# A change to a kernel

A Trainium2 kernel in raw Bass. Each change is traced through the code before it is run; then its result is given, and at the end why.

## The inputs

From the reference program:

~~~python
kernel_name = 'mk_adj_resnorm_d2_adj_64_b86e5b'
_drawn_inputs = setup_inputs
def setup_inputs(seed: int = 0):
    np.random.seed(seed)
    _w = jnp.asarray
    def _rec_inputs():
        import jax
        import jax.numpy as jnp
        _gk = jax.random.key(seed)
        x = -9.806e-05 + 1 * jax.random.normal(jax.random.fold_in(_gk, 1), (8192, 64), jnp.float32)
        _a = jax.random.bernoulli(jax.random.fold_in(_gk, 2), 0.00195312, (8192, 8192))
        adj = _a.astype(jnp.int32)
        return x, adj
    x, adj = _rec_inputs()
    def _L0_gnn_setup():
        import jax, jax.numpy as jnp
        import numpy as np
        ALPHA = 0.2
        NEG_BIG = -9000000000000000.0
        key = jax.random.key(seed)
        k1, k2, k3, k4, k5 = jax.random.split(key, 5)
        N, M, F_in, F_out = (8192, 8192, 64, 64)
        item_embs = jax.random.normal(k1, (N, F_in), dtype=jnp.float32)
        entity_embs = jax.random.normal(k2, (M, F_in), dtype=jnp.float32)
        adj = jax.random.randint(k3, (N, M), 0, 2, dtype=jnp.int32)
        W = jax.random.normal(k4, (F_in, F_out), dtype=jnp.float32)
        a = jax.random.normal(k5, (2 * F_out, 1), dtype=jnp.float32)
        return {'item_embs': item_embs, 'entity_embs': entity_embs, 'adj': adj, 'W': W, 'a': a}
    _L0_gnn_all = _L0_gnn_setup()
    _L0_gnn_in = {k: v for k, v in _L0_gnn_all.items() if k in ('entity_embs', 'W', 'a', )}
    del _L0_gnn_all
    def _L1_gnn_setup():
        import jax, jax.numpy as jnp
        import numpy as np
        N = 20000
        F = 64
        O = 64
        key = jax.random.key(seed)
        k1, k2, k3 = jax.random.split(key, 3)
        x = jax.random.normal(k1, (N, F), dtype=jnp.float32)
        adj = jax.random.randint(k2, (N, N), 0, 2, dtype=jnp.int32)
        stdv = float(np.sqrt(6.0 / (2 * F + O)))
        weight = jax.random.uniform(k3, (2 * F, O), dtype=jnp.float32, minval=-stdv, maxval=stdv)
        bias = jnp.zeros((O,), dtype=jnp.float32)
        return {'x': x, 'adj': adj, 'weight': weight, 'bias': bias}
    _L1_gnn_all = _L1_gnn_setup()
    _L1_gnn_in = {k: v for k, v in _L1_gnn_all.items() if k in ('weight', 'bias', )}
    del _L1_gnn_all
    return {
        "x": x,
        "adj": adj,
        "L0_gnn_entity_embs": _L0_gnn_in["entity_embs"],
        "L0_gnn_W": _L0_gnn_in["W"],
        "L0_gnn_a": _L0_gnn_in["a"],
        "L1_gnn_weight": _L1_gnn_in["weight"],
        "L1_gnn_bias": _L1_gnn_in["bias"],
    }
def setup_inputs(seed=0):
    import zlib
    import numpy as np
    out = dict(_drawn_inputs(seed))
    spreads = {'L1_gnn_bias': (0.0, 0.1)}
    factors = {}
    for name, (base, spread) in spreads.items():
        noise = np.random.default_rng([zlib.crc32(name.encode()), seed]).standard_normal(out[name].shape)
        drawn = base * np.exp(spread * noise) if base else spread * noise
        out[name] = jnp.asarray(drawn.astype(out[name].dtype))
    for name, factor in factors.items():
        out[name] = (out[name] * factor).astype(out[name].dtype)
    return out
~~~

## The kernel

This version passes the check below. Parts that the changes do not touch are left out, as marked.

~~~python
from contextlib import ExitStack
import concourse.bass as bass
from concourse import mybir
F32 = mybir.dt.float32
BF16 = mybir.dt.bfloat16
F16 = mybir.dt.float16
I16 = mybir.dt.int16
I32 = mybir.dt.int32
FP8 = mybir.dt.float8e4
ALU = mybir.AluOpType
ACT = mybir.ActivationFunctionType
AX = mybir.AxisListType
RMAX = bass.bass_isa.ReduceOp.max
P = 128
N = 8192
F = 64
IB = 1024
BLOCKS = N // IB
IT = IB // P
TILES = N // P
J = 125
JT = 66
JLAST = N - (JT - 1) * J
PAIR = 2
PW = PAIR * IB
BP = JT // PAIR
TOTAL = BLOCKS * BP
RING = 24
SLOTS = 6
ESLOTS = 4
SPREAD = 9
SPLIT = 112
WARM = 10
LEAD = 21
PROBS = 4
GROUP = 3
GROUPS = BP // GROUP
FE = F + 1
XW = 2 * F + 2
XU = 2 * F + 1
HALF = 512
HT = HALF // P
QUART = IB // 4
COL = 32
BIG = float(2 ** 30)
SLOPE = 0.2
REST = 1.0 - SLOPE
CODES = 8000.0
CODE0 = 130.0
NONE2 = 0x3F803F80
LO = 2048.0
EPS = 1e-5
VEC_EVERY = 6
UNITS = [(0, k0, k1) for k0, k1 in ((0, 6), (6, 13), (13, 22), (22, BP))]
UNITS += [(b, k0, k1) for b in range(1, BLOCKS) for k0, k1 in ((0, 17), (17, BP))]
U = len(UNITS)
TURN_BEST, TURN_PARTS, TAKE_ROWS = (6, 18), (4, 21), (3, 21)
def first_pair(u):
    return UNITS[u][0] * BP + UNITS[u][1]
def pairs_of(u):
    return UNITS[u][2] - UNITS[u][1]
def opens(u):
    return UNITS[u][1] == 0
def closes(u):
    return UNITS[u][2] == BP
def ahead(u):
    return 1 <= u <= 3
def by_vector(g):
    return False
def vector_relus(g):
    return sum(by_vector(n) for n in range(g + 1))
def scalar_relus(g):
    return g + 1 - vector_relus(g)
def tiles_ready(b):
    return JT if b == BLOCKS - 1 else (b + 1) * IB // J
def gnn_program(nc, x_t, adj_t, ent_t, w_t, a_col, wt1, bias1, out):
    s_row = nc.dram_tensor("s_row", (TILES, P), F32, kind="Internal").ap()
    edges = nc.dram_tensor("edges", (TOTAL, P, PW // 2), I16, kind="Internal").ap()
    x16_d = nc.dram_tensor("x16_d", (N, XW), F16, kind="Internal").ap()
    x1_d = nc.dram_tensor("x1_d", (BLOCKS, P, IT * F), F32, kind="Internal").ap()
    ctx = ExitStack()
    with ctx:
        def sb(name, shape, dt):
            return ctx.enter_context(nc.sbuf_tensor(name, shape, dt))
        def sem(name):
            return ctx.enter_context(nc.semaphore(name))
# ... lines 87 to 89 left out
        prob = sb("prob", [P, PROBS, IB], F32)
# ... lines 91 to 100 left out
        ident = sb("ident", [P, P], F32)
# ... lines 102 to 114 left out
        mom = sb("mom", [P, 8, IT], F32)
# ... lines 116 to 118 left out
        denT = sb("denT", [P, QUART], F32)
        acc0 = sb("acc0", [P, IT, FE], F32)
        xblk = sb("xblk", [P, IT, F], F32)
        ya = sb("ya", [P, IT, F], F32)
        yb = sb("yb", [P, IT, F], F32)
        x16 = sb("x16", [P, IT, XW], F16)
        wt_s = sb("wt_s", [P, F], F32)
        bias_s = sb("bias_s", [P, F], F32)
        w_s = sb("w_s", [F, F], F32)
        a_s = sb("a_s", [F, 2], F32)
        a_bc = accT[0:F, 0:2 * P].rearrange("p (k m) -> p k m", k=2)
        tmp = off[0:J, 11 * PW:11 * PW + 2 * JT * F].bitcast(F32).rearrange("p (t f) -> p t f", f=F)
        edge2 = [off[:, v * (GROUP * PW // 2):(v + 1) * (GROUP * PW // 2)].bitcast(FP8)
                 for v in range(GROUPS)]
        x16_all = adjb[:, :, :].rearrange("p a b -> p (a b)")[0:J, 0:JT * XW].bitcast(F16)\
            .rearrange("p (t w) -> p t w", t=JT)
        agg = ent[:, 0:19, :].rearrange("p a b -> p (a b)")[:, 0:9 * XU].rearrange("p (t w) -> p t w", t=9)
        nx = prob[:, 0, :].rearrange("p (t w) -> p t w", t=IT)
        nxT = prob[:, 1, :]
        ps = ctx.enter_context(nc.psum_tensor("ps", [P, 8, HALF], F32))
        score = [ps[:, 2 * n:2 * n + 2, :].rearrange("p a b -> p (a b)") for n in range(2)]
        turn = ps[:, 6:8, :].rearrange("p a (t w) -> p (a t) w", w=P)
        turn_b = ps[:, 6, :].bitcast(BF16).rearrange("p (t w) -> p t w", w=P)
        turn_r = ps[0:3, 6, :].bitcast(BF16)
        turn_s = ps[0:IT, 6, 0:P]
        turn_f = turn[:, HT:2 * HT, :].rearrange("p t (h f) -> p h t f", h=2)
        turn_d = turn[:, 0:2, :].rearrange("p q (r w) -> p r q w", r=4)[:, :, :, 0]
        agg_ps = [ps[:, 3 * n:3 * n + 3, 0:3 * XU] for n in range(2)]
        ld_ent = sem("ld_ent")
        xs_ld = [sem(f"xs_ld{k}") for k in range(2)]
        ld_w = sem("ld_w")
        ld_1 = sem("ld_1")
# ... lines 151 to 160 left out
        split_step = sem("split_step")
# ... lines 162 to 178 left out
        rowst_in = sem("rowst_in")
# ... lines 180 to 189 left out
        evac_step = sem("evac_step")
# ... lines 191 to 197 left out
        x16_in = sem("x16_in")
        x16_st = sem("x16_st")
        x1_st = sem("x1_st")
        e2_ld = [sem(f"e2_ld{v}") for v in range(GROUPS)]
        x2_clear = sem("x2_clear")
        x2_ld = [sem(f"x2_ld{b}") for b in range(BLOCKS)]
        e2_used = sem("e2_used")
        agg_free = sem("agg_free")
        nx_ld = sem("nx_ld")
        nx_in = sem("nx_in")
        nx_x_in = sem("nx_x_in")
        nx_T = sem("nx_T")
        nxT_in = sem("nxT_in")
        y_ps = sem("y_ps")
        fin_step = sem("fin_step")
        out_in = sem("out_in")
        out_st = sem("out_st")
        block = ctx.enter_context(nc.Block())
        def whole(ap):
            return ap.rearrange("a p n -> (a p) n")
        def over_f(ap):
            return ap.unsqueeze(2).to_broadcast([P, IT, F])
        def over_t(ap):
            return ap.unsqueeze(1).to_broadcast([P, IT, F])
        def feat(acc):
            return acc[:, :, 0:F].rearrange("p (h t) f -> p h t f", h=2)
        def dens(acc):
            return acc[:, :, F:FE].rearrange("p (r q) o -> p r (q o)", r=4)
        def slot(q):
            return (q % RING) * PW
        def slot_runs(u):
            q0, n = first_pair(u), pairs_of(u)
            head = min(n, RING - q0 % RING)
            runs = []
            for q, m in ((q0, head), (q0 + head, n - head)):
                for k in range(0, m, SPREAD):
                    runs.append((slot(q + k), min(SPREAD, m - k) * PAIR))
            return runs
        def rows_due(u):
            return 16 * sum(len(slot_runs(v)) for v in range(u + 1))
        def last_tile(u):
            return (first_pair(u) + pairs_of(u)) * PAIR
        def edge_load(sp, b, v):
            sp.dma_start(edge2[v].bitcast(I16).rearrange("p (k n) -> p k n", k=GROUP),
                         edges[bass.ds(b * BP + v * GROUP, GROUP)]
                         .rearrange("k p n -> p k n")).then_inc(e2_ld[v], 16)
        @block.sync
        def _(sp):
            def load_xs(b):
                if b >= 2:
                    sp.wait_ge(s_in, b - 1)
                sp.dma_start(xs[:, b % 2, :, :].rearrange("p t f -> p (t f)"),
                             x_t.rearrange("p (b n) -> b p n", b=BLOCKS)[b]).then_inc(xs_ld[b % 2], 16)
            sp.dma_start(w_s[:], w_t).then_inc(ld_w, 16)
            sp.dma_start(a_s[:], a_col).then_inc(ld_w, 16)
            load_xs(0)
            sp.dma_start(ent[:], ent_t.rearrange("p (t f) -> p t f", f=F)).then_inc(ld_ent, 16)
            load_xs(1)
            sp.dma_start(wt_s[:], wt1).then_inc(ld_1, 16)
            sp.dma_start(bias_s[:], bias1.to_broadcast([P, F])).then_inc(ld_1, 16)
            def load_s(b):
                sp.wait_ge(srows_in, b + 1)
                sp.dma_start(s_row[b * IT:(b + 1) * IT], s_rows[:, :]).then_inc(srow_out, 16)
                sp.wait_ge(srow_out, 16 * (b + 1))
                sp.dma_start(s_bc[:, b % 2, :], s_row.rearrange("(b t) p -> b (t p)", b=BLOCKS)[b:b + 1]
                             .to_broadcast([P, IB])).then_inc(sbc_ld[b % 2], 16)
            def load_x(b):
                sp.dma_start(xblk[:].rearrange("p t f -> p (t f)"),
                             x_t.rearrange("p (b n) -> b p n", b=BLOCKS)[b]).then_inc(xblk_ld, 16)
            def store_x1(b):
                sp.wait_ge(x16_in, b + 1)
                sp.dma_start(x16_d[b * IB:(b + 1) * IB].rearrange("(t p) w -> p t w", p=P), x16[:, :, :])\
                  .then_inc(x16_st, 16)
                sp.dma_start(x1_d[b], ya[:, :, :].rearrange("p t f -> p (t f)")).then_inc(x1_st, 16)
            load_s(0)
            load_s(1)
            load_x(0)
            for u in range(U):
                b = UNITS[u][0]
                if opens(u) and b >= 2:
                    store_x1(b - 2)
                    load_x(b - 1)
                if opens(u) and b and b + 1 < BLOCKS:
                    load_xs(b + 1)
                if closes(u) and b >= 1 and b + 1 < BLOCKS:
                    sp.wait_ge(sums_in, last_tile(u - 2))
                    load_s(b + 1)
            for v in range(GROUPS):
                sp.wait_ge(score_in, (TOTAL - RING + (3 * (v + 1) + 1) // 2) * PAIR)
                for k in range(ESLOTS):
                    sp.wait_ge(edge_st[k], 16 * (TOTAL // ESLOTS))
                edge_load(sp, 0, v)
            store_x1(BLOCKS - 2)
            load_x(BLOCKS - 1)
            sp.wait_ge(x2_clear, 1)
            for b in range(BLOCKS):
                if b == BLOCKS - 1:
                    store_x1(b)
                sp.wait_ge(x16_st, 16 * (b + 1))
                t0, t1 = tiles_ready(b - 1) if b else 0, min(tiles_ready(b), JT - 1)
                for p0, p1 in ((0, SPLIT), (SPLIT, J)):
                    sp.dma_start(x16_all[p0:p1, t0:t1, :],
                                 x16_d[t0 * J:t1 * J].rearrange("(t p) w -> p t w", p=J)[p0:p1]).then_inc(x2_ld[b], 16)
            sp.dma_start(x16_all[0:JLAST, JT - 1, :], x16_d[(JT - 1) * J:N]).then_inc(x2_ld[BLOCKS - 1], 16)
            with sp.Fori(1, BLOCKS) as b:
                for v in range(GROUPS):
                    sp.wait_ge(e2_used, (b - 1) * GROUPS + (v + 1))
                    edge_load(sp, b, v)
        @block.gpsimd
        def _(pool):
            pool.memset(ident[:], 0.0).then_inc(pool_c, 1)
            pool.memset(half[:], -0.5).then_inc(pool_c, 1)
            pool.wait_ge(pool_c, 2)
            pool.affine_select(out=ident[:], in_=ident[:], compare_op=ALU.not_equal, fill=1.0, base=0,
                               pattern=[[-1, P]], channel_multiplier=1).then_inc(pool_c, 1)
            def load_adj(q):
                pool.dma_start(adjb[:, q % SLOTS, :], adj_t[q]).then_inc(adj_ld[q % SLOTS], 16)
            def power(b):
                pool.wait_ge(var_in, b + 1)
                pool.tensor_tensor(mom[:, 7, :], mom[:, 6, :], half[:, :], ALU.pow).then_inc(var_out, 1)
            pool.wait_ge(ld_ent, 16)
            load_adj(0)
# ... lines 320 to 324 left out
            def place_rows(u):
                pool.wait_ge(rowst_in, u + 1)
                for at, n in slot_runs(u):
                    pool.dma_start(off[J:P, at:at + n * IB].rearrange("k (t i) -> k t i", i=IB),
                                   rowst[:, :].unsqueeze(1).to_broadcast([3, n, IB])).then_inc(rows_ld, 16)
# ... lines 330 to 347 left out
        def _(dve):
            V = nc.vector
            at = [0]
            def link(ins, sem_, base=0):
                at[0] += 1
                ins.then_inc(sem_, 1)
                dve.wait_ge(sem_, base + at[0])
            def clear_best(b):
                V.memset(best[:].bitcast(I32), NONE2).then_inc(best_clear, 1)
                dve.wait_ge(best_clear, b + 1)
# ... lines 358 to 366 left out
            dve.wait_ge(pool_c, 3)
            V.tensor_copy(ident16[:], ident[:]).then_inc(prep, 1)
            link(V.memset(negrow[:, J:P], 0.0), prep, 1)
            link(V.tensor_scalar(negrow[0:J, 0:J], ident[0:J, 0:J], -BIG, None, ALU.mult), prep, 1)
            V.memset(x16[:, :, 2 * F:2 * F + 1], 1.0).then_inc(prep, 1)
            V.memset(x16[:, :, 2 * F + 1:XW], 0.0).then_inc(prep, 1)
            clear_best(0)
            dve.wait_ge(prep, 11)
            at[0] = 11
            dve.wait_ge(wa_ps, 1)
            V.tensor_copy(wa[:], ps[:, 6, 0:2 * F].rearrange("p (k f) -> p k f", k=2)).then_inc(wa_in, 1)
            dve.wait_ge(wa_in, 1)
            def item_logits(b):
                dve.wait_ge(xs_ld[b % 2], b // 2 * 16 + 16)
                x_b = xs[:, b % 2, :, :]
                V.tensor_tensor(x_b, x_b, wa[:, 0, :].unsqueeze(1).to_broadcast([P, IT, F]), ALU.mult)\
                    .then_inc(s_step, 1)
                dve.wait_ge(s_step, b + 1)
                V.tensor_reduce(s_col[:, b * IT:(b + 1) * IT], x_b, AX.X, ALU.add).then_inc(s_in, 1)
            item_logits(0)
            dve.wait_ge(ld_ent, 16)
# ... lines 388 to 390 left out
            link(V.tensor_reduce(small[0:J, 8:9], t_lo[0:J], AX.X, ALU.min), prep)
            V.tensor_scalar(small[0:J, 1:2], small[0:J, 8:9], -1.0, None, ALU.mult).then_inc(range_in, 1)
            dve.wait_ge(range_out, 1)
            link(V.tensor_tensor(small[:, 4:5], small[:, 2:3], small[:, 3:4], ALU.add), prep)
# ... lines 395 to 403 left out
            link(V.tensor_scalar(t_hi[0:J], t_lo[0:J], REST, None, ALU.mult), prep)
            V.tensor_scalar(t_lo[0:J], t_lo[0:J], SLOPE, None, ALU.mult).then_inc(t_in, 1)
            item_logits(1)
            def sweep(q):
# ... lines 408 to 415 left out
                if q >= ESLOTS:
                    dve.wait_ge(edge_st[q % ESLOTS], q // ESLOTS * 16)
                V.tensor_scalar(edge[:, q % ESLOTS, :], a, 1.0, None, ALU.is_equal).then_inc(edge_in, 1)
                dve.wait_ge(off_in, (q + 1) * PAIR)
                if q:
                    dve.wait_ge(best_up, q)
                V.tensor_tensor(best[0:J], best[0:J], off[0:J, s:s + PW], ALU.min).then_inc(best_up, 1)
            def vector_relu(g):
                b, jt = divmod(g, JT)
                dve.wait_ge(sbc_ld[b % 2], b // 2 * 16 + 16)
                dve.wait_ge(prob_in, g - 1)
                V.tensor_scalar(score[g % 2][0:J], s_bc[0:J, b % 2, :], t_hi[0:J, jt:jt + 1], 0.0,
                                ALU.add, ALU.max).then_inc(vrelu_in, 1)
            def relus_behind(q):
                for g in range((q - LEAD) * PAIR, (q - LEAD + 1) * PAIR):
                    if by_vector(g):
                        vector_relu(g)
            STATS = 8
            def close_best(u):
                b = UNITS[u][0]
                dve.wait_ge(best_up, first_pair(u) + pairs_of(u))
                V.tensor_tensor(best16[0:J, :], best[0:J, 0:IB], best[0:J, IB:PW], ALU.min).then_inc(best_in, 1)
                if closes(u) and b + 1 < BLOCKS:
                    dve.wait_ge(best_in, u + 1)
                    clear_best(b + 1)
            def stats(u):
                at[0] = 0
                b = UNITS[u][0]
                def step(ins):
                    link(ins, stat_step, u * STATS)
                if u == 0:
                    dve.wait_ge(mean_ps, 1)
                    V.tensor_reduce(mean_e[:], ps[:, 7, :].rearrange("p (t f) -> p f t", f=F),
                                    AX.X, ALU.add).then_inc(mean_step, 1)
                    dve.wait_ge(mean_step, 1)
                    V.tensor_scalar(mean_e[:], mean_e[:], 1.0 / N, None, ALU.mult).then_inc(mean_step, 1)
                    dve.wait_ge(s_in, 1)
                dve.wait_ge(best_T, u + 1)
# ... lines 454 to 464 left out
                step(V.tensor_copy(parts[:, :, 1], stat[:, 4, :]))
                V.tensor_tensor(parts[:, :, 2], stat[:, 4, :], parts[:, :, 1], ALU.subtract).then_inc(parts_in, 1)
                if not opens(u):
                    V.tensor_tensor(shift[:, u % 2, :], maxes[:, (u - 1) % 2, :], maxes[:, u % 2, :],
                                    ALU.subtract).then_inc(shift_in, 1)
                assert at[0] == STATS
            EVAC = 2
            def evac(u):
                at[0] = 0
                def step(ins):
                    link(ins, evac_step, EVAC * u)
                if opens(u):
                    dve.wait_ge(acc_T, u + 1)
                    step(V.tensor_copy(feat(acc0), turn_f))
                    step(V.tensor_copy(dens(acc0), turn_d))
                    return
                dve.wait_ge(decay_in, sum(not opens(v) for v in range(u + 1)))
                V.tensor_tensor(acc0[:, :, :], acc0[:, :, :],
                                decay[:, u % 2, :].unsqueeze(2).to_broadcast([P, IT, FE]), ALU.mult)\
                    .then_inc(evac_in, 1)
                dve.wait_ge(evac_in, sum(not opens(v) for v in range(u + 1)))
                dve.wait_ge(acc_T, u + 1)
                step(V.tensor_tensor(feat(acc0), turn_f, feat(acc0), ALU.add))
                step(V.tensor_tensor(dens(acc0), turn_d, dens(acc0), ALU.add))
            EPI = 14
            def weigh(b):
                at[0] = 0
                def step(ins):
                    link(ins, epi_step, b * EPI)
# ... lines 494 to 504 left out
                step(V.tensor_tensor(ya[:], ya[:], xblk[:], ALU.add))
                V.tensor_scalar(yb[:], ya[:], 0.0, None, ALU.min).then_inc(elu_in, 1)
            def norm(step, b):
                step(V.tensor_reduce(mom[:, 3, :], ya[:], AX.X, ALU.add))
                step(V.tensor_scalar(mom[:, 4, :], mom[:, 3, :], 1.0 / F, None, ALU.mult))
                step(V.tensor_tensor(ya[:], ya[:], over_f(mom[:, 4, :]), ALU.subtract))
                step(V.tensor_tensor(yb[:], ya[:], ya[:], ALU.mult))
                step(V.tensor_reduce(mom[:, 5, :], yb[:], AX.X, ALU.add))
                V.tensor_scalar(mom[:, 6, :], mom[:, 5, :], 1.0 / F, EPS, ALU.mult, ALU.add).then_inc(var_in, 1)
            def add_elu(b):
                at[0] = 7
                def step(ins):
                    link(ins, epi_step, b * EPI)
                dve.wait_ge(elu_out, b + 1)
                step(V.scalar_tensor_tensor(ya[:], ya[:], 0.0, yb[:], ALU.max, ALU.add))
                step(V.scalar_tensor_tensor(ya[:], ya[:], -1.0, xblk[:], ALU.add, ALU.add))
                norm(step, b)
                assert at[0] == EPI
            def split_x1(b):
                dve.wait_ge(var_out, b + 1)
                V.tensor_tensor(ya[:], ya[:], over_f(mom[:, 7, :]), ALU.mult).then_inc(split_step, 1)
                dve.wait_ge(split_step, b * 3 + 1)
                V.tensor_copy(x16[:, :, 0:F], ya[:]).then_inc(split_step, 1)
                dve.wait_ge(split_step, b * 3 + 2)
                V.tensor_tensor(yb[:], ya[:], x16[:, :, 0:F], ALU.subtract).then_inc(split_step, 1)
                dve.wait_ge(split_step, b * 3 + 3)
                V.tensor_scalar(x16[:, :, F:2 * F], yb[:], LO, None, ALU.mult).then_inc(x16_in, 1)
            for u in range(U):
                q0, n = first_pair(u), pairs_of(u)
                b = UNITS[u][0]
                for k in range(n):
                    if opens(u) and b >= 2 and k == 8:
                        item_logits(b)
                    sweep(q0 + k)
                    relus_behind(q0 + k)
                    if k == 0 and ahead(u - 1):
                        stats(u - 1)
                    if u >= 3 and closes(u - 3):
                        if k == 4:
                            add_elu(b - 2)
                        if k == 6:
                            split_x1(b - 2)
                    if u >= 2 and k == n - 3:
                        evac(u - 2)
                        if closes(u - 2):
                            weigh(b - 1)
                close_best(u)
                if not ahead(u):
                    stats(u)
            V.memset(x16_all[:, JT - 1, :], 0.0).then_inc(x2_clear, 1)
            last = BLOCKS - 1
            for k in range(LEAD):
                relus_behind(TOTAL + k)
                if k == 3:
                    add_elu(last - 1)
                if k == 5:
                    split_x1(last - 1)
                if k == 8:
                    evac(U - 2)
            dve.wait_ge(prob_in, BLOCKS * JT)
            V.memset(agg_ps[0], 0.0).then_inc(agg_free, 1)
            evac(U - 1)
            weigh(last)
            dve.wait_ge(acc_in, U)
            V.memset(agg_ps[1], 0.0).then_inc(agg_free, 1)
            add_elu(last)
            split_x1(last)
            FIN = 10
            def layer1_end(b, n, first=False):
                at[0] = 0
                def step(ins):
                    link(ins, fin_step, b * FIN)
                dve.wait_ge(e2_used, (b + 1) * GROUPS)
                step(V.tensor_copy(agg.rearrange("p (a t) w -> p a (t w)", a=3), agg_ps[n]))
                step(V.reciprocal(mom[:, 0, :], agg[:, 0:IT, 2 * F:XU].rearrange("p t o -> p (t o)")))
                if first:
                    dve.wait_ge(x1_st, 16 * BLOCKS)
                else:
                    dve.wait_ge(out_st, b * 16)
                step(V.scalar_tensor_tensor(ya[:], agg[:, 0:IT, F:2 * F], 1.0 / LO, agg[:, 0:IT, 0:F],
                                            ALU.mult, ALU.add))
                V.tensor_tensor(nx[:, :, 0:F], ya[:], over_f(mom[:, 0, :]), ALU.mult).then_inc(nx_in, 1)
                V.memset(agg_ps[n], 0.0).then_inc(agg_free, 1)
                dve.wait_ge(nx_ld, b * 16 + 16)
                step(V.tensor_tensor(yb[:], xblk[:], over_t(bias_s[:]), ALU.add))
                dve.wait_ge(y_ps, b + 1)
                step(V.tensor_tensor(ya[:], ps[:, 6, :].rearrange("p (t f) -> p t f", f=F), yb[:], ALU.add))
                norm(step, b + BLOCKS)
                dve.wait_ge(var_out, b + (BLOCKS + 1))
                V.tensor_tensor(ya[:], ya[:], over_f(mom[:, 7, :]), ALU.mult).then_inc(out_in, 1)
                assert at[0] == FIN
            dve.wait_ge(ld_1, 32)
            layer1_end(0, 0, True)
            layer1_end(1, 1)
            with dve.Fori(1, BLOCKS // 2) as two:
                for n in range(2):
                    layer1_end(two * 2 + n, n)
        @block.scalar
        def _(act):
            A = nc.scalar
            def relu(g):
                if by_vector(g):
                    return
                b, jt = divmod(g, JT)
                if jt == 0:
                    act.wait_ge(sbc_ld[b % 2], b // 2 * 16 + 16)
                if g >= 2:
                    act.wait_ge(prob_in, g - 1)
                A.activation(score[g % 2][0:J], s_bc[0:J, b % 2, :], ACT.Relu,
                             bias=t_hi[0:J, jt:jt + 1]).then_inc(relu_in, 1)
            def exp(g):
                act.wait_ge(score_in, g + 1)
                if g >= PROBS:
                    act.wait_ge(sums_in, g - PROBS + 1)
                jt = g % JT
                A.activation(prob[0:J, g % PROBS, :], score[g % 2][0:J], ACT.Exp,
                             bias=t_lo[0:J, jt:jt + 1]).then_inc(prob_in, 1)
            def take_sums(u):
                act.wait_ge(sums_in, last_tile(u))
                if u:
                    act.wait_ge(acc_T, u)
                A.copy(accT[:, :], ps[:, 4, :])
                A.copy(denT[:, :], ps[:, 5, 0:QUART]).then_inc(acc_in, 1)
            def take_rows(u):
                act.wait_ge(parts_T, u + 1)
                if u:
                    act.wait_ge(rows_ld, rows_due(u - 1))
                A.copy(rowst[:, :], turn_r).then_inc(rowst_in, 1)
            def take_items(b):
                act.wait_ge(s_T, b + 1)
                if b:
                    act.wait_ge(srow_out, 16 * b)
                A.activation(s_rows[:, :], turn_s, ACT.Copy, scale=REST).then_inc(srows_in, 1)
            def exp_decay(u):
                act.wait_ge(shift_in, sum(not opens(v) for v in range(u + 1)))
                A.activation(decay[:, u % 2, :], shift[:, u % 2, :], ACT.Exp).then_inc(decay_in, 1)
            def exp_elu(b):
                act.wait_ge(elu_in, b + 1)
                A.activation(yb[:], yb[:], ACT.Exp).then_inc(elu_out, 1)
            take_items(0)
            take_items(1)
            act.wait_ge(t_in, 1)
            take_rows(0)
            act.wait_ge(sbc_ld[0], 16)
            G = BLOCKS * JT
            relu(0)
# ... lines 651 to 672 left out
            def layer1(b, first=False):
                if not first:
                    act.wait_ge(out_in, b)
                    act.dma_start(whole(out[bass.ds(b - 1, 1)]), ya[:].rearrange("p t f -> p (t f)"))\
                        .then_inc(out_st, 16)
                act.dma_start(xblk[:].rearrange("p t f -> p (t f)"), whole(x1_d[bass.ds(b, 1)]))\
                    .then_inc(nx_ld, 16)
                act.wait_ge(nx_ld, b * 16 + 16)
                A.copy(nx[:, :, F:2 * F], xblk[:]).then_inc(nx_x_in, 1)
                act.wait_ge(nx_T, b + 1)
                A.copy(nxT, turn.rearrange("p t w -> p (t w)")).then_inc(nxT_in, 1)
            act.wait_ge(x1_st, 16 * BLOCKS)
            layer1(0, True)
            with act.Fori(1, BLOCKS) as b:
                layer1(b)
            act.wait_ge(out_in, BLOCKS)
            act.dma_start(out[BLOCKS - 1], ya[:].rearrange("p t f -> p (t f)")).then_inc(out_st, 16)
            act.wait_ge(out_st, 16 * BLOCKS)
        @block.tensor
        def _(pe):
            M = nc.tensor.matmul
            pe.wait_ge(ld_w, 32)
            pe.wait_ge(prep, 6)
            for k in range(2):
                ins = M(ps[:, 6, k * F:(k + 1) * F], a_bc[:, k, :], w_s[:, :], start=True, stop=True)
            ins.then_inc(wa_ps, 1)
            def turn_items(b):
                pe.wait_ge(s_in, b + 1)
                if b:
                    pe.wait_ge(srows_in, b)
                nc.tensor.transpose(turn_s, s_col[:, b * IT:(b + 1) * IT], ident[:, :]).then_inc(s_T, 1)
            pe.wait_ge(prep, 11)
            for n in range(2):
                for h in range(2):
                    M(score[n][:, h * HALF:h * HALF + P], ident16[:, :], negrow[:, :], start=True, stop=True,
                      skip_group_check=True)
                    for at in range(P, HALF, P):
                        M(score[n][:, h * HALF + at:h * HALF + at + P], ident16[:, :], negrow[:, :], start=False,
                          stop=True, skip_group_check=True)
            pe.wait_ge(wa_in, 1)
            turn_items(0)
            pe.wait_ge(ld_ent, 16)
            EIGHT = HALF // F
            whole_eights = (JT - 1) // EIGHT
# ... lines 717 to 725 left out
            def turn_best(u):
                pe.wait_ge(best_in, u + 1)
                if u:
                    pe.wait_ge(rowst_in, u)
                else:
                    pe.wait_ge(srows_in, 2)
                for t in range(IT):
                    ins = nc.tensor.transpose(turn_b[:, t, 0:J], best16[0:J, t * P:(t + 1) * P], ident16[0:J, 0:J])
                ins.then_inc(best_T, 1)
            def turn_parts(u):
                pe.wait_ge(parts_in, u + 1)
                for t in range(IT):
                    ins = nc.tensor.transpose(turn_r[:, t * P:(t + 1) * P], parts[:, t, :], ident16[:, :])
                ins.then_inc(parts_T, 1)
            def turn_sums(u):
                pe.wait_ge(acc_in, u + 1)
                if u == 0:
                    pe.wait_ge(mean_step, 2)
                for t in range(HT):
                    nc.tensor.transpose(turn[:, HT + t, :], accT[:, t * P:(t + 1) * P], ident[:, :])
                for t in range(2):
                    ins = nc.tensor.transpose(turn[:, t, :], denT[:, t * P:(t + 1) * P], ident[:, :])
                ins.then_inc(acc_T, 1)
            def add(g):
                q = g // PAIR
                if by_vector(g):
                    pe.wait_ge(vrelu_in, vector_relus(g))
                else:
                    pe.wait_ge(relu_in, scalar_relus(g))
                at = slot(q) + g % PAIR * IB
                for h in range(2):
                    ins = M(score[g % 2][:, h * HALF:(h + 1) * HALF], negrow[:, :],
                            off[:, at + h * HALF:at + (h + 1) * HALF], start=False, stop=True, skip_group_check=True)
                ins.then_inc(score_in, 1)
            def gather(g, fresh):
                pe.wait_ge(prob_in, g + 1)
                jt = g % JT
                pr = prob[0:J, g % PROBS, :]
                for h in range(2):
                    M(ps[h * F:(h + 1) * F, 4, :], ent[0:J, jt, :], pr[:, h * HALF:(h + 1) * HALF],
                      start=fresh, stop=True, skip_group_check=True)
                for r in range(4):
                    ins = M(ps[r * COL:(r + 1) * COL, 5, 0:QUART], ones[0:J, 0:COL],
                            pr[:, r * QUART:(r + 1) * QUART], start=fresh, stop=True, skip_group_check=True)
                ins.then_inc(sums_in, 1)
# ... lines 771 to 773 left out
            turn_parts(0)
            pe.wait_ge(rows_ld, rows_due(0))
            add(0)
            G = BLOCKS * JT
            for u in range(U):
                n = PAIR * pairs_of(u)
                early = UNITS[u][0] == 0
                for t in range(n):
                    g = first_pair(u) * PAIR + t
                    if t == 2 and closes(u) and 1 <= UNITS[u][0] < BLOCKS - 1:
                        turn_items(UNITS[u][0] + 1)
                    if t == 6 and u:
                        if closes(u) and 1 <= UNITS[u][0] < BLOCKS - 1:
                            pe.wait_ge(srows_in, UNITS[u][0] + 2)
                        turn_sums(u - 1)
                    if u + 1 < U and t == (n - TURN_BEST[0] if early else TURN_BEST[1]):
                        turn_best(u + 1)
                    if u + 1 < U and t == (n - TURN_PARTS[0] if early else TURN_PARTS[1]):
                        turn_parts(u + 1)
                    if t + 1 == n and u + 1 < U:
                        pe.wait_ge(rows_ld, rows_due(u + 1))
                    if g + 1 < G:
                        add(g + 1)
                    if t == 1 and u:
                        pe.wait_ge(acc_in, u)
                    if g:
                        gather(g - 1, t == 1)
            gather(G - 1, False)
            pe.wait_ge(evac_step, 2 * (U - 1))
            turn_sums(U - 1)
            def edges_of(b, n, then, first=False):
                pe.wait_ge(agg_free, b + 1)
                for v in range(GROUPS):
                    pe.wait_ge(e2_ld[v], b * 16 + 16)
                    pe.sem_inc(e2_seen, 1)
                    if first:
                        due = [k for k in range(BLOCKS) if tiles_ready(k) >= (v + 1) * GROUP * PAIR][0]
                        pe.wait_ge(x2_ld[due], 32 if due < BLOCKS - 1 else 48)
                    for t in range(GROUP * PAIR):
                        for m in range(IT):
                            ins = M(agg_ps[n][:, m // 3, (m % 3) * XU:(m % 3 + 1) * XU],
                                    edge2[v][0:J, t * IB + m * P:t * IB + (m + 1) * P],
                                    x16_all[:, v * GROUP * PAIR + t, 0:XU], start=False, stop=True,
                                    skip_group_check=True)
                    ins.then_inc(e2_used, 1)
                    if v in then:
                        then[v]()
            def turn_nx(b):
                pe.wait_ge(nx_in, b + 1)
                pe.wait_ge(nx_x_in, b + 1)
                for m in range(IT):
                    ins = nc.tensor.transpose(turn[:, m, :], nx[:, m, :], ident[:, :])
                ins.then_inc(nx_T, 1)
            def apply_weight(b):
                pe.wait_ge(nxT_in, b + 1)
                for m in range(IT):
                    ins = M(ps[:, 6, m * F:(m + 1) * F], nxT[:, m * P:(m + 1) * P], wt_s[:, :],
                            start=True, stop=True)
                ins.then_inc(y_ps, 1)
            def behind(b):
                return {4: lambda: turn_nx(b), 6: lambda: apply_weight(b)}
            edges_of(0, 0, {}, True)
            with pe.Fori(0, BLOCKS // 2 - 1) as two:
                edges_of(two * 2 + 1, 1, behind(two * 2))
                edges_of(two * 2 + 2, 0, behind(two * 2 + 1))
            edges_of(BLOCKS - 1, 1, behind(BLOCKS - 2))
            turn_nx(BLOCKS - 1)
            apply_weight(BLOCKS - 1)
def kernel(x, adj, L0_gnn_entity_embs, L0_gnn_W, L0_gnn_a, L1_gnn_weight, L1_gnn_bias):
    import numpy as np
    import concourse.bacc as bacc
    from concourse.bass_utils import run_bass_kernel_spmd
    def tiled(a, p):
        rows = np.asarray(a).reshape(-1, p, F).transpose(1, 0, 2).reshape(p, -1)
        return np.ascontiguousarray(np.concatenate([rows, np.zeros((P - p, rows.shape[1]), rows.dtype)]))
    adj = np.asarray(adj)
    ent = np.asarray(L0_gnn_entity_embs)
    ent_p = np.concatenate([ent, np.broadcast_to(ent[0:1], (JT * J - N, F))])
    adj_p = np.zeros((N, JT * J), adj.dtype)
    adj_p[:, :N] = adj
    adj_t = np.zeros((TOTAL, P, PW), adj.dtype)
    adj_t[:, :J] = adj_p.reshape(BLOCKS, IB, BP, PAIR, J).transpose(0, 2, 4, 3, 1).reshape(TOTAL, J, PW)
    arrays = {
        "x_t": tiled(x, P),
        "adj_t": adj_t,
        "ent_t": tiled(ent_p, J),
        "w_t": np.ascontiguousarray(np.asarray(L0_gnn_W).T),
        "a_col": np.ascontiguousarray(np.asarray(L0_gnn_a).reshape(2, F).T),
        "wt1": np.ascontiguousarray(np.asarray(L1_gnn_weight)),
        "bias1": np.ascontiguousarray(np.asarray(L1_gnn_bias).reshape(1, F)),
    }
    nc = bacc.Bacc("TRN2", target_bir_lowering=False, num_devices=1)
    args = [nc.dram_tensor(k, a.shape, mybir.dt.from_np(a.dtype), kind="ExternalInput").ap()
            for k, a in arrays.items()]
    out = nc.dram_tensor("out", (BLOCKS, P, IT * F), F32, kind="ExternalOutput").ap()
    gnn_program(nc, *args, out)
    got = run_bass_kernel_spmd(nc, [arrays], core_ids=[0]).results[0]["out"]
    return np.ascontiguousarray(np.asarray(got).reshape(BLOCKS, P, IT, F).transpose(0, 2, 1, 3)).reshape(N, F)
~~~

## The check

Each version is built for the chip and then run in the instruction-level simulator with its race detector on. The run must end, and the outputs must be finite and agree with the reference within bounds. A version can fail by a data race, a semaphore race, a deadlock, NaN or inf, wrong values, a read of memory that it has not written, or a refusal by the build. The simulator fills memory that was never written with NaN and refuses most reads of bytes that still belong to an earlier tile.

## Change 1, to the kernel above

~~~diff
--- before.py
+++ after.py
@@ -122,7 +122,7 @@
         ya = sb("ya", [P, IT, F], F32)
         yb = sb("yb", [P, IT, F], F32)
         x16 = sb("x16", [P, IT, XW], F16)
-        wt_s = sb("wt_s", [P, F], F32)
+        wt_s = sb("wt_s", [P, 2 * F], F32)
         bias_s = sb("bias_s", [P, F], F32)
         w_s = sb("w_s", [F, F], F32)
         a_s = sb("a_s", [F, 2], F32)
@@ -133,14 +133,15 @@
         x16_all = adjb[:, :, :].rearrange("p a b -> p (a b)")[0:J, 0:JT * XW].bitcast(F16)\
             .rearrange("p (t w) -> p t w", t=JT)
         agg = ent[:, 0:19, :].rearrange("p a b -> p (a b)")[:, 0:9 * XU].rearrange("p (t w) -> p t w", t=9)
-        nx = prob[:, 0, :].rearrange("p (t w) -> p t w", t=IT)
-        nxT = prob[:, 1, :]
+        x1T = yb[:, :, :].rearrange("p t f -> p (t f)")
         ps = ctx.enter_context(nc.psum_tensor("ps", [P, 8, HALF], F32))
         score = [ps[:, 2 * n:2 * n + 2, :].rearrange("p a b -> p (a b)") for n in range(2)]
         turn = ps[:, 6:8, :].rearrange("p a (t w) -> p (a t) w", w=P)
         turn_b = ps[:, 6, :].bitcast(BF16).rearrange("p (t w) -> p t w", w=P)
         turn_r = ps[0:3, 6, :].bitcast(BF16)
         turn_s = ps[0:IT, 6, 0:P]
+        yz = ps[:, 6:8, :].rearrange("p a (t w) -> p (a t) w", w=P)
+        turn_x = ps[:, 7, :]
         turn_f = turn[:, HT:2 * HT, :].rearrange("p t (h f) -> p h t f", h=2)
         turn_d = turn[:, 0:2, :].rearrange("p q (r w) -> p r q w", r=4)[:, :, :, 0]
         agg_ps = [ps[:, 3 * n:3 * n + 3, 0:3 * XU] for n in range(2)]
@@ -203,12 +204,12 @@
         x2_ld = [sem(f"x2_ld{b}") for b in range(BLOCKS)]
         e2_used = sem("e2_used")
         agg_free = sem("agg_free")
-        nx_ld = sem("nx_ld")
-        nx_in = sem("nx_in")
-        nx_x_in = sem("nx_x_in")
-        nx_T = sem("nx_T")
-        nxT_in = sem("nxT_in")
-        y_ps = sem("y_ps")
+        x1_in = sem("x1_in")
+        x1_T = sem("x1_T")
+        x1T_in = sem("x1T_in")
+        yz_ps = sem("yz_ps")
+        yz_read = sem("yz_read")
+        z_ld = sem("z_ld")
         fin_step = sem("fin_step")
         out_in = sem("out_in")
         out_st = sem("out_st")
@@ -253,7 +254,9 @@
             load_xs(0)
             sp.dma_start(ent[:], ent_t.rearrange("p (t f) -> p t f", f=F)).then_inc(ld_ent, 16)
             load_xs(1)
-            sp.dma_start(wt_s[:], wt1).then_inc(ld_1, 16)
+            for h in range(2):
+                sp.dma_start(wt_s[h * F:(h + 1) * F, :].rearrange("f (k o) -> f k o", k=2),
+                             wt1.rearrange("(k f) o -> f k o", k=2)).then_inc(ld_1, 16)
             sp.dma_start(bias_s[:], bias1.to_broadcast([P, F])).then_inc(ld_1, 16)
             def load_s(b):
                 sp.wait_ge(srows_in, b + 1)
@@ -275,10 +278,12 @@
             for u in range(U):
                 b = UNITS[u][0]
                 if opens(u) and b >= 2:
-                    store_x1(b - 2)
+                    sp.wait_ge(x1_in, b - 1)
                     load_x(b - 1)
                 if opens(u) and b and b + 1 < BLOCKS:
                     load_xs(b + 1)
+                if closes(u) and b >= 2:
+                    store_x1(b - 2)
                 if closes(u) and b >= 1 and b + 1 < BLOCKS:
                     sp.wait_ge(sums_in, last_tile(u - 2))
                     load_s(b + 1)
@@ -287,8 +292,9 @@
                 for k in range(ESLOTS):
                     sp.wait_ge(edge_st[k], 16 * (TOTAL // ESLOTS))
                 edge_load(sp, 0, v)
+            sp.wait_ge(x1_in, BLOCKS - 1)
+            load_x(BLOCKS - 1)
             store_x1(BLOCKS - 2)
-            load_x(BLOCKS - 1)
             sp.wait_ge(x2_clear, 1)
             for b in range(BLOCKS):
                 if b == BLOCKS - 1:
@@ -520,15 +526,23 @@
                 step(V.scalar_tensor_tensor(ya[:], ya[:], -1.0, xblk[:], ALU.add, ALU.add))
                 norm(step, b)
                 assert at[0] == EPI
-            def split_x1(b):
+            def take_x1(b):
                 dve.wait_ge(var_out, b + 1)
-                V.tensor_tensor(ya[:], ya[:], over_f(mom[:, 7, :]), ALU.mult).then_inc(split_step, 1)
-                dve.wait_ge(split_step, b * 3 + 1)
-                V.tensor_copy(x16[:, :, 0:F], ya[:]).then_inc(split_step, 1)
+                V.tensor_tensor(ya[:], ya[:], over_f(mom[:, 7, :]), ALU.mult).then_inc(x1_in, 1)
+            def copy_x1T(b):
+                dve.wait_ge(x1_T, b + 1)
+                V.tensor_copy(x1T, turn_x).then_inc(x1T_in, 1)
+            def split_yz(b):
+                dve.wait_ge(yz_ps, b + 1)
+                V.tensor_copy(x16[:, :, 0:F], yz[:, :, 0:F]).then_inc(split_step, 1)
+                V.tensor_tensor(ya[:], ya[:], yz[:, :, F:2 * F], ALU.add).then_inc(split_step, 1)
                 dve.wait_ge(split_step, b * 3 + 2)
-                V.tensor_tensor(yb[:], ya[:], x16[:, :, 0:F], ALU.subtract).then_inc(split_step, 1)
+                V.tensor_tensor(yb[:], yz[:, :, 0:F], x16[:, :, 0:F], ALU.subtract).then_inc(split_step, 1)
                 dve.wait_ge(split_step, b * 3 + 3)
-                V.tensor_scalar(x16[:, :, F:2 * F], yb[:], LO, None, ALU.mult).then_inc(x16_in, 1)
+                V.tensor_scalar(x16[:, :, F:2 * F], yb[:], LO, None, ALU.mult).then_inc(yz_read, 1)
+                if b == 0:
+                    dve.wait_ge(ld_1, 48)
+                V.tensor_tensor(ya[:], ya[:], over_t(bias_s[:]), ALU.add).then_inc(x16_in, 1)
             for u in range(U):
                 q0, n = first_pair(u), pairs_of(u)
                 b = UNITS[u][0]
@@ -543,7 +557,12 @@
                         if k == 4:
                             add_elu(b - 2)
                         if k == 6:
-                            split_x1(b - 2)
+                            take_x1(b - 2)
+                    if closes(u) and b >= 2:
+                        if k == 4:
+                            copy_x1T(b - 2)
+                        if k == 7:
+                            split_yz(b - 2)
                     if u >= 2 and k == n - 3:
                         evac(u - 2)
                         if closes(u - 2):
@@ -558,9 +577,13 @@
                 if k == 3:
                     add_elu(last - 1)
                 if k == 5:
-                    split_x1(last - 1)
+                    take_x1(last - 1)
                 if k == 8:
                     evac(U - 2)
+                if k == 13:
+                    copy_x1T(last - 1)
+                if k == 15:
+                    split_yz(last - 1)
             dve.wait_ge(prob_in, BLOCKS * JT)
             V.memset(agg_ps[0], 0.0).then_inc(agg_free, 1)
             evac(U - 1)
@@ -568,7 +591,9 @@
             dve.wait_ge(acc_in, U)
             V.memset(agg_ps[1], 0.0).then_inc(agg_free, 1)
             add_elu(last)
-            split_x1(last)
+            take_x1(last)
+            copy_x1T(last)
+            split_yz(last)
             FIN = 10
             def layer1_end(b, n, first=False):
                 at[0] = 0
@@ -583,17 +608,14 @@
                     dve.wait_ge(out_st, b * 16)
                 step(V.scalar_tensor_tensor(ya[:], agg[:, 0:IT, F:2 * F], 1.0 / LO, agg[:, 0:IT, 0:F],
                                             ALU.mult, ALU.add))
-                V.tensor_tensor(nx[:, :, 0:F], ya[:], over_f(mom[:, 0, :]), ALU.mult).then_inc(nx_in, 1)
                 V.memset(agg_ps[n], 0.0).then_inc(agg_free, 1)
-                dve.wait_ge(nx_ld, b * 16 + 16)
-                step(V.tensor_tensor(yb[:], xblk[:], over_t(bias_s[:]), ALU.add))
-                dve.wait_ge(y_ps, b + 1)
-                step(V.tensor_tensor(ya[:], ps[:, 6, :].rearrange("p (t f) -> p t f", f=F), yb[:], ALU.add))
+                step(V.tensor_tensor(ya[:], ya[:], over_f(mom[:, 0, :]), ALU.mult))
+                dve.wait_ge(z_ld, b * 16 + 16)
+                step(V.tensor_tensor(ya[:], ya[:], xblk[:], ALU.add))
                 norm(step, b + BLOCKS)
                 dve.wait_ge(var_out, b + (BLOCKS + 1))
                 V.tensor_tensor(ya[:], ya[:], over_f(mom[:, 7, :]), ALU.mult).then_inc(out_in, 1)
                 assert at[0] == FIN
-            dve.wait_ge(ld_1, 32)
             layer1_end(0, 0, True)
             layer1_end(1, 1)
             with dve.Fori(1, BLOCKS // 2) as two:
@@ -676,11 +698,7 @@
                     act.dma_start(whole(out[bass.ds(b - 1, 1)]), ya[:].rearrange("p t f -> p (t f)"))\
                         .then_inc(out_st, 16)
                 act.dma_start(xblk[:].rearrange("p t f -> p (t f)"), whole(x1_d[bass.ds(b, 1)]))\
-                    .then_inc(nx_ld, 16)
-                act.wait_ge(nx_ld, b * 16 + 16)
-                A.copy(nx[:, :, F:2 * F], xblk[:]).then_inc(nx_x_in, 1)
-                act.wait_ge(nx_T, b + 1)
-                A.copy(nxT, turn.rearrange("p t w -> p (t w)")).then_inc(nxT_in, 1)
+                    .then_inc(z_ld, 16)
             act.wait_ge(x1_st, 16 * BLOCKS)
             layer1(0, True)
             with act.Fori(1, BLOCKS) as b:
@@ -746,6 +764,21 @@
                 for t in range(2):
                     ins = nc.tensor.transpose(turn[:, t, :], denT[:, t * P:(t + 1) * P], ident[:, :])
                 ins.then_inc(acc_T, 1)
+            def turn_x1(b):
+                pe.wait_ge(x1_in, b + 1)
+                flat = ya[:, :, :].rearrange("p t f -> p (t f)")
+                for n in range(HT):
+                    ins = nc.tensor.transpose(turn_x[:, n * P:(n + 1) * P], flat[:, n * P:(n + 1) * P], ident[:, :])
+                ins.then_inc(x1_T, 1)
+            def weigh_x1(b):
+                pe.wait_ge(x1T_in, b + 1)
+                if b == 0:
+                    pe.wait_ge(ld_1, 48)
+                for t in range(IT):
+                    n, h = divmod(t, 2)
+                    ins = M(yz[:, t, :], x1T[h * F:(h + 1) * F, n * P:(n + 1) * P], wt_s[h * F:(h + 1) * F, :],
+                            start=True, stop=True)
+                ins.then_inc(yz_ps, 1)
             def add(g):
                 q = g // PAIR
                 if by_vector(g):
@@ -785,11 +818,22 @@
                     if t == 6 and u:
                         if closes(u) and 1 <= UNITS[u][0] < BLOCKS - 1:
                             pe.wait_ge(srows_in, UNITS[u][0] + 2)
+                        if opens(u) and UNITS[u][0] >= 2:
+                            pe.wait_ge(yz_read, UNITS[u][0] - 1)
                         turn_sums(u - 1)
                     if u + 1 < U and t == (n - TURN_BEST[0] if early else TURN_BEST[1]):
                         turn_best(u + 1)
                     if u + 1 < U and t == (n - TURN_PARTS[0] if early else TURN_PARTS[1]):
                         turn_parts(u + 1)
+                    if closes(u) and UNITS[u][0] >= 1:
+                        if t == 24:
+                            if u + 1 < U:
+                                pe.wait_ge(rowst_in, u + 2)
+                            else:
+                                pe.wait_ge(evac_step, 2 * (U - 1))
+                            turn_x1(UNITS[u][0] - 1)
+                        if t == 28:
+                            weigh_x1(UNITS[u][0] - 1)
                     if t + 1 == n and u + 1 < U:
                         pe.wait_ge(rows_ld, rows_due(u + 1))
                     if g + 1 < G:
@@ -799,7 +843,7 @@
                     if g:
                         gather(g - 1, t == 1)
             gather(G - 1, False)
-            pe.wait_ge(evac_step, 2 * (U - 1))
+            pe.wait_ge(yz_read, BLOCKS - 1)
             turn_sums(U - 1)
             def edges_of(b, n, then, first=False):
                 pe.wait_ge(agg_free, b + 1)
@@ -818,27 +862,11 @@
                     ins.then_inc(e2_used, 1)
                     if v in then:
                         then[v]()
-            def turn_nx(b):
-                pe.wait_ge(nx_in, b + 1)
-                pe.wait_ge(nx_x_in, b + 1)
-                for m in range(IT):
-                    ins = nc.tensor.transpose(turn[:, m, :], nx[:, m, :], ident[:, :])
-                ins.then_inc(nx_T, 1)
-            def apply_weight(b):
-                pe.wait_ge(nxT_in, b + 1)
-                for m in range(IT):
-                    ins = M(ps[:, 6, m * F:(m + 1) * F], nxT[:, m * P:(m + 1) * P], wt_s[:, :],
-                            start=True, stop=True)
-                ins.then_inc(y_ps, 1)
-            def behind(b):
-                return {4: lambda: turn_nx(b), 6: lambda: apply_weight(b)}
-            edges_of(0, 0, {}, True)
+            edges_of(0, 0, {6: lambda: turn_x1(BLOCKS - 1), 7: lambda: weigh_x1(BLOCKS - 1)}, True)
             with pe.Fori(0, BLOCKS // 2 - 1) as two:
-                edges_of(two * 2 + 1, 1, behind(two * 2))
-                edges_of(two * 2 + 2, 0, behind(two * 2 + 1))
-            edges_of(BLOCKS - 1, 1, behind(BLOCKS - 2))
-            turn_nx(BLOCKS - 1)
-            apply_weight(BLOCKS - 1)
+                edges_of(two * 2 + 1, 1, {})
+                edges_of(two * 2 + 2, 0, {})
+            edges_of(BLOCKS - 1, 1, {})
 def kernel(x, adj, L0_gnn_entity_embs, L0_gnn_W, L0_gnn_a, L1_gnn_weight, L1_gnn_bias):
     import numpy as np
     import concourse.bacc as bacc
~~~

### Trace

1. The diff, in order.
   - `wt_s` grows to `[P, 2 * F]`, 256 more bytes per partition.
   - `nx`/`nxT` go. `x1T` views `yb`; `yz` views banks 6 and 7; `turn_x` is bank 7.
   - Six semaphores are replaced by `x1_in`, `x1_T`, `x1T_in`, `yz_ps`, `yz_read`, `z_ld`.
   - SP: two weight loads on `ld_1` (total 48); `load_x` waits on `x1_in`; `store_x1(b - 2)` moves to the closing unit; the last `load_x` goes before the store.
   - DVE: `split_x1` becomes `take_x1`, `copy_x1T`, `split_yz`; `layer1_end` loses its weight part.
   - ACT: `layer1` keeps only the DMAs.
   - PE: `turn_x1` and `weigh_x1` at t 24 and 28 of closing units, a `yz_read` wait at t 6, and calls after v 6 and 7 of `edges_of(0, ...)`.

2. Algebra. The old result was agg@W0 + x1@W1 + bias + x1. Now `x16` carries x1@W0 as high and scaled low halves. `ya` becomes x1 + `yz[:, :, F:2 * F]` + bias, goes to `x1_d`, and `layer1_end` adds it to the sums divided by the count. Row scaling commutes with W0, so the value is equal. The weight DMA puts W0 in columns 0:64 and W1 in 64:128, on both partition halves.

3. Layout. `flat[:, n*128:(n+1)*128]` holds tiles 2n and 2n+1, so its transpose has tile 2n on partitions 0:64 and 2n+1 on 64:128. `weigh_x1` with t = 5 has n, h = 2, 1 and reads partitions 64:128, columns 256:384. Both operands start at partition 64, and the output is 128 by 128 in bank 7. All is fp32. `start=True` clears a whole bank's bits but not its data, and each product is a single matmul, so nothing is lost. Each vector instruction has at most one PSUM tensor input.

4. Is bank 7 free for `turn_x1`? In closing unit u at t 24, its last contents came from `turn_sums(u-1)` at t 6, read by `evac(u-1)`. DVE runs that in unit u+1 at k = n-3, before `close_best(u+1)` raises `best_in` to u+2, which `turn_best(u+1)` at t 18 awaits. The last unit has no such turn, and `pe.wait_ge(evac_step, 2 * (U - 1))` = 34 covers evacs 0 to 16. Bank 6 holds the row parts; `rowst_in >= u + 2` says that ACT has read them. Closed.

5. Are the products overwritten early? `turn_sums` at t 6 of the next opening unit waits `yz_read >= block - 1`. That increment sits on the fourth instruction of `split_yz`, which itself waits `b * 3 + 3`, hence all three PSUM reads. No turn lies between t 28 and that t 6. At the end, `yz_read >= 7` precedes `turn_sums(17)`.

6. Deadlock at t 28? Block b's closing unit starts at pair 33b+17. `copy_x1T(b-2)` follows sweep 33b+21, while PE sits at pair 33b-2. That ring slot was used by pair 33b-3, whose adds (t 26 and 27) are issued. The distance is 23 pairs. The existing `turn_best` at t 18 waits for DVE to finish 33b+16 while PE is at 33b-7, also 23, so the unseen producer of `off` is asked for no greater lead. At t 24 `x1_in` needs `take_x1` at sweep 33b+6, already passed for that `turn_best`. Closed for middle units.

7. The last unit: DVE's tail runs `add_elu(6)` at k 3, `take_x1` at 5, `evac(16)` at 8, copy at 13, split at 15. `evac(16)` waits `acc_T` 17, from t 6. The tail needs `exp_elu(6)`, whose ACT position is left out; the earlier units need it before t 18 of the matching closing unit. No cycle shows. SP's `store_x1(5)` waits `x16_in` 6, from k 7 of that unit, and `load_x(7)` waits `x1_in` 7.

8. `edges_of(0)`: v = 7 needs 48 tiles; `tiles_ready(5)` = 49, so `x2_ld[5]` suffices. Block 7 is first needed at v = 9 (60 tiles), after `weigh_x1(7)`. Its store then follows `split_yz(7)`. No cycle.

9. SBUF reuse. `copy_x1T` overwrites `yb` after the norm's linked reads; `split_yz` overwrites it only after `yz_ps`, when PE has read it. `ya` is changed after `x1_T`, hence after the transposes. `x16_in` is raised by the instruction after the one that writes `x16[:, :, F:2 * F]`; is the store early? The Trainium skill's PSUM page gives VectorE a strict FIFO queue, and the later full-size add cannot complete ahead of the earlier one. Reuse of `ya` and `x16` across blocks depends on waits in the omitted part of `weigh`; its place after `split_yz` (k 13 against k 7) keeps the order those waits had.

10. Layer 1 counts: copy, reciprocal, combine, multiply, add make 5, and `norm` adds 5, equal to `FIN` = 10. ACT loads `xblk` only after `x1_st` 128, then after `out_in`. `z_ld` has one load in flight. `ya` waits `out_st` b*16. The bias is covered by `ld_1` 48 in `split_yz(0)`, and PE waits the same before its first use.

11. PE against itself: tiles 0 and 1 of `weigh_x1` have K = 64 on rows 0:64 and 64:128, and both write bank 6 on all quadrants, with no wait between. The Trainium skill's PSUM page warns that writes from different row tiles to one bank and quadrant can collide, with error or wrong data. Tiles 2 to 7 alternate likewise. On the chip this is a real hazard. The columns are disjoint, so no bytes overlap, and both come from one queue in program order. Whether the simulator's detector treats two matmuls of one engine as a conflict is not settled by any printed line.

12. Weighing: values, counts, bank hand-offs and waits hold as far as printed. The riskiest new access is `weigh_x1`'s write of banks 6 and 7. Against other engines it is closed by the `rowst_in`/`evac_step` wait and `x1T_in`; within PE it is ordered only by the queue. A pass is the likelier forecast, with a reported bank conflict as the main alternative, then a hang through the unseen ACT loop.

Verdict before the run: it passes the check (chance of passing: 66 in 100).

### Result

The version failed with a data race.

~~~text
PsumBankConflict: PSUM bank conflict (core 0): PE WRITE(ps) and the earlier PE WRITE(ps) both use PSUM bank 6, partitions 0-31, and nothing orders them: the earlier instruction is PE instruction #1208 and engine PE is only synchronized with PE instructions through #1193. PSUM collision: two Tensor Engine matmuls from different row tiles (stationary operands at SBUF partitions 0 and 64, tiling mode 64x128) write the same PSUM bank quadrant (partitions 0-127 and 0-127) without ordering. The PE array runs different row tiles of one tiling mode concurrently; on trn2 this is NRT error 1004 (PSUM_COLLISION) at 4 or more fp32 columns per matmul and silently wrong sums at 1-2 columns.
Prior Instruction I-9129 :  PE Matmult wait:S[ld_1]>=48 out=[dt.float32@ps_set+3072:[[4096, 128], [1, 128]]] in=[dt.float32@wt_s_set:[[128, 64], [1, 128]], dt.float32@yb_set:[[512, 64], [1, 128]]] start_tensor_calc=True stop_tensor_calc=True tile_size=(64, 128) tile_position=(0, 0) 
Current Instruction I-9130 :  PE Matmult out=[dt.float32@ps_set+3200:[[4096, 128], [1, 128]]] in=[dt.float32@wt_s_set+8192:[[128, 64], [1, 128]], dt.float32@yb_set+32768:[[512, 64], [1, 128]]] start_tensor_calc=True stop_tensor_calc=True tile_size=(64, 128) tile_position=(64, 0) 
~~~

## Trying a fix

Step 11 found it: I-9129 (tile 0, row 0) and I-9130 (tile 1, row 64) in `weigh_x1` write bank 6 unordered; tiles 2 to 7 alternate alike. The repair groups tiles by `h` and waits between groups, keeping the layout that `split_yz` reads.

~~~diff
--- before.py
+++ after.py
@@ -534,5 +534,5 @@
                 V.tensor_copy(x1T, turn_x).then_inc(x1T_in, 1)
             def split_yz(b):
-                dve.wait_ge(yz_ps, b + 1)
+                dve.wait_ge(yz_ps, b * 2 + 2)
                 V.tensor_copy(x16[:, :, 0:F], yz[:, :, 0:F]).then_inc(split_step, 1)
                 V.tensor_tensor(ya[:], ya[:], yz[:, :, F:2 * F], ALU.add).then_inc(split_step, 1)
@@ -775,9 +775,11 @@
                 if b == 0:
                     pe.wait_ge(ld_1, 48)
-                for t in range(IT):
-                    n, h = divmod(t, 2)
-                    ins = M(yz[:, t, :], x1T[h * F:(h + 1) * F, n * P:(n + 1) * P], wt_s[h * F:(h + 1) * F, :],
-                            start=True, stop=True)
-                ins.then_inc(yz_ps, 1)
+                for h in range(2):
+                    if h:
+                        pe.wait_ge(yz_ps, b * 2 + 1)
+                    for n in range(HT):
+                        ins = M(yz[:, n * 2 + h, :], x1T[h * F:(h + 1) * F, n * P:(n + 1) * P],
+                                wt_s[h * F:(h + 1) * F, :], start=True, stop=True)
+                    ins.then_inc(yz_ps, 1)
             def add(g):
                 q = g // PAIR
~~~

Four products from partition 0 finish before four from partition 64 start, so no two row tiles meet in bank 6 or 7. `yz_ps` now rises by two per block: PE waits for `b * 2 + 1`, DVE for `b * 2 + 2`, and the second increment follows PE's wait. No memory or semaphore is added. The first failure stopped the run early, so a hang in the last unit, through left-out ACT or pool lines, remains the main risk. Chance of passing: 77 in 100.

The patched version passed the check.

The run confirms the wait between the two groups in `weigh_x1` and the doubled `yz_ps` counts as one patch; neither hunk was run alone, and the patched version was not run on a chip. It cures the fault, since products of the second row tile now start only after those of the first. It gives up their overlap across banks 6 and 7. The layout of `yz` is another place to mend.

## Why change 1 failed

The rule is in the Trainium skill's PSUM page: different row tiles may not access one PSUM bank at the same time, and software must order them. Disjoint columns do not help. Before the change `apply_weight` read `nxT[:, m * P:(m + 1) * P]` and `wt_s[:, :]` on all 128 partitions, so its products shared one row tile and queue order was enough. The fault is real on a chip: the page measured an error for outputs this wide.

The trace in hindsight. Step 11 found the place and the rule, then let it go: "Whether the simulator's detector treats two matmuls of one engine as a conflict is not settled by any printed line." It leaned on "both come from one queue in program order", though the page it cited makes row tiles the exception to that comfort. The check names a race detector, and the shared bank was already worked out; that should have decided the forecast. Step 12 then counts "bank hand-offs" among the things that hold, against what step 11 had just found within PE.

Step 3 looked at the same operands, noted partitions 64:128, and closed with "nothing is lost", considering only the written bits.

In step 6, "already passed for that `turn_best`" is sound: sweep 33b+6 precedes the 33b+16 that `turn_best` needs. Step 9's FIFO argument for the early `x16_in` concerns a store that waits on a later vector instruction. The failing run stopped before it could test this, but the patched version keeps that line and passed the check.

To carry over. When matmuls contract over part of the 128 rows, from different start partitions, compute bank and row tile for each output: two row tiles of one tiling mode writing one PSUM bank and quadrant need a wait, an explicit drain or separate banks, even from one TensorE queue and at disjoint columns.
